# A change to a kernel

A Trainium2 kernel in raw Bass. Each change is traced through the code before it is run; then its result is given, and at the end why.

## The inputs

From the reference program:

~~~python
kernel_name = 'mk_lm_tower_d1_tok_ids512_r4_d8cc5d'
~~~

The reference program's inputs, by name, type and shape:

~~~text
x: int32 [32, 256]
L0_tok_emb_table: float32 [125, 128]
L0_tok_conv_w: float32 [128, 4, 2]
L0_attn_Wq: float32 [128, 128]
L0_attn_Wk: float32 [128, 128]
L0_attn_Wv: float32 [128, 128]
L0_attn_rel_pos_bias: float32 [1, 8, 127]
L0_ffn_gate_weight: float32 [16, 128]
L0_ffn_w1: float32 [16, 512, 128]
L0_ffn_w2: float32 [16, 128, 512]
~~~

## The kernel

This version passes the check below. Parts that the changes do not touch are left out, as marked.

~~~python
from contextlib import ExitStack
import concourse.bass as bass
from concourse import mybir
# ... lines 4 to 9 stand in the diff
P = 128
BATCH, T, D = 32, 256, 128
NT = T // P
TILES = BATCH * NT
H, HD = 8, 16
VW = 32
# ... lines 16 to 19 left out
E, F = 16, 512
TOP_K = 2
CAP = BATCH * T + P
ZERO_ROW = E * CAP
BLOCKS = -(-(BATCH * T * TOP_K // P + E - 1) // 4) * 4
EPS = 1e-5
# ... lines 26 to 37 stand in the diff
    for s in range(FIRST_STEP, LAST_STEP + 1):
        step(lambda d: Batch(s + d))
def wait(eng, semaphore, count):
    if not isinstance(count, int) or count > 0:
        eng.wait_ge(semaphore, count)
def tower_kernel(nc, x, emb, conv_w, wq, wk, wv, rel_bias, gate_w, w1, w2, out):
    with ExitStack() as ctx:
        def sb(name, shape, dt=F32):
            return ctx.enter_context(nc.sbuf_tensor(name, shape, dt))
# ... lines 47 to 58 left out
        minus_sel = sb("minus_sel", [P, H, P], BF16)
        group_mask = sb("group_mask", [P, P])
        tile_mask = sb("tile_mask", [P, 8])
        vocab_i = sb("vocab_i", [P, 1], I32)
# ... lines 63 to 69 stand in the diff
        w_nat = sb("w_nat", [P, 3, P])
        gate_nat = sb("gate_nat", [E, D])
        emb_nat = sb("emb_nat", [VOCAB, D])
# ... lines 73 to 88 left out
        bias = bias_flat.rearrange("p (h u) -> p h u", h=H)
# ... lines 90 to 94 left out
        tok = [sb(f"tok{i}", [P, T], I32) for i in range(2)]
        onehot = [sb(f"onehot{i}", [P, 1 + T]) for i in range(2)]
        hres = sb("hres", [P, TILES, D])
        stats = [sb(f"stats{i}", [P, NT, 6]) for i in range(2)]
        moments = [sb(f"moments{i}", [P, NT, 2]) for i in range(2)]
        var_eps = [sb(f"var_eps{i}", [P, NT]) for i in range(2)]
        rstd = [sb(f"rstd{i}", [P, NT]) for i in range(2)]
        xn = [sb(f"xn{i}", [P, NT, D]) for i in range(2)]
# ... lines 103 to 110 stand in the diff
        maxT = [sb(f"maxT{i}", [P, T], BF16) for i in range(2)]
        probs = sb("probs", [P, H, NT * T])
        oT = sb("oT", [P, 2 * T])
        o_rec = sb("o_rec", [P, NT * H])
        o_norm = sb("o_norm", [P, NT, D])
        stats2 = sb("stats2", [P, NT, 6])
        moments2 = sb("moments2", [P, NT, 2])
        var_eps2 = sb("var_eps2", [P, NT])
        rstd2 = sb("rstd2", [P, NT])
# ... lines 120 to 129 stand in the diff
        slot = sb("slot", [P, NT, E])
        slot_of = sb("slot_of", [P, TOP_K, NT, E])
        slot_f = sb("slot_f", [P, TOP_K * NT])
        slot_i = [sb(f"slot_i{i}", [P, TOP_K * NT], I32) for i in range(2)]
        gap_all = sb("gap_all", [P, TILES])
        chosen_all = sb("chosen_all", [P, TOP_K, TILES, E], BF16)
        sums = scored[:, :, :, :].rearrange("p a h t -> p (a h t)")
        hidden = [probs[:, i, :] for i in range(2)]
# ... lines 138 to 157 left out
        share = sb("share", [P, TOP_K, TILES])
        gates_k = probs[:, 4:8, :].rearrange("p a (k t e) -> p (a k) (t e)", k=1, e=E).rearrange(
            "p (k a) (t e) -> p k (a t) e", k=TOP_K, e=E)
# ... lines 161 to 167 stand in the diff
        ps_val = pb("ps_val")
        bank_a, bank_b, bank_c = pb("bank_a"), pb("bank_b"), pb("bank_c")
        emb_ps, xnT_ps = bank_a[:, 0:T], bank_a[:, T:2 * T]
        v_ps, w1_ps = bank_a[:, 0:T], bank_a[:, T:2 * T]
        qk_ps = bank_b[:, :]
        o_ps = bank_b[:, :]
        xn2T_ps = bank_c[:, 0:T]
        max_ps = bank_c[0:2 * H, T:T + P].bitcast(BF16)
        logit_ps = bank_c[:, 384:384 + NT * E]
        rank_ps = bank_c[:, 416:416 + NT * E]
        up_ps = ps_score + ps_turn
        turn_ps = [bank_a[:, 0:P], bank_b[:, 0:P]]
        names = """plan_done padded block_turned result_done stored sums_zero gap_exp_done gate_mm gateT_done up_mm
# ... lines 181 to 244 stand in the diff
            sp.wait_ge(S["plan_done"], 1)
            with sp.Fori(0, E) as e:
                end = sp.value_load(end_i[0:1, bass.ds(e, 1)], min_val=0, max_val=ZERO_ROW - P)
                sp.dma_start(expert_rows[bass.ds(end, P), :], zeros[:, :]).then_inc(S["padded"], 16)
            sp.wait_ge(S["zero_row_out"], 16)
            sp.wait_ge(S["padded"], 16 * E)
            sp.wait_ge(S["val_mm"], 2 * BATCH)
            sp.wait_ge(S["plan_done"], 2)
            def load(quad, u):
                k = 4 * quad + u
                wait(sp, S["block_turned"], k - 3)
                row = sp.value_load(plan_i[0:1, bass.ds(k, 1)], min_val=0, max_val=ZERO_ROW)
                sp.dma_start(block_rows[u], expert_rows[bass.ds(row, P), :]).then_inc(block_in[u], 16)
# ... lines 258 to 263 left out
            for i in range(TILES // 4):
                sp.wait_ge(S["result_done"], i + 1)
                sp.dma_start(out_v[:, 4 * i:4 * i + 4, :], hres[:, 4 * i:4 * i + 4, :]).then_inc(S["stored"], 16)
            sp.wait_ge(S["stored"], 16 * (TILES // 4))
        def finish_gpsimd(g):
            g.wait_ge(S["scored_dve"], NT * H * BATCH)
            g.dma_start(w2_nat[:, :, :], w2.rearrange("e d f -> d e f")).then_inc(S["w2_in"], 16)
# ... lines 271 to 277 stand in the diff
                act.copy(gateT_all[:, 4 * i:4 * i + 4, :].rearrange("p g t -> p (g t)"), bank[:, :]).then_inc(
                    S["gateT_done"], 1)
            def silu(quad, u):
# ... lines 281 to 289 left out
        def finish_vector(v):
            done = 0
            def link(ins):
                nonlocal done
                done += 1
                ins.then_inc(S["plan_dve"], 1)
                v.wait_ge(S["plan_dve"], done)
            v.wait_ge(S["count_mm"], 1)
            link(v.tensor_copy(counts[:, :], bank_c[:, 0:E]))
            v.tensor_tensor(end_i[:, :], counts[:, :], region[:, :], ALU.add).then_inc(S["plan_done"], 1)
# ... lines 300 to 319 left out
            v.wait_ge(S["turned_mm"], H * BATCH)
            v.memset(sums[:, 0:E * F // 2], 0.0).then_inc(S["sums_zero"], 1)
            v.wait_ge(S["gap_exp_done"], 1)
            v.wait_ge(S["chosen_kept"], BATCH)
            v.wait_ge(S["val_mm"], 2 * BATCH)
# ... lines 325 to 330 left out
            v.tensor_tensor(gates[:, :, :], gates_k[:, 0, :, :], gates_k[:, 1, :, :], ALU.add).then_inc(
# ... lines 332 to 337 left out
            def add_hidden(quad, u):
# ... lines 339 to 343 left out
                v.tensor_tensor(here, here, hidden[u % 2], ALU.add).then_inc(S["summed"], 1)
# ... lines 345 to 369 left out
            v.tensor_tensor(y_block[:, :, :], bank_c[:, 0:P].unsqueeze(1).broadcast_to([P, 8, D]),
                            tile_mask[:, :].unsqueeze(2).broadcast_to([P, 8, D]), ALU.mult).then_inc(
                S["y_block_done"], 1)
            for i in range(TILES // 4):
                v.wait_ge(S["mix_mm"], i + 1)
                here = hres[:, 4 * i:4 * i + 4, :].rearrange("p t d -> p (t d)")
                v.tensor_tensor(here, here, up_ps[i % 4][:, :], ALU.add).then_inc(S["result_done"], 1)
        def finish_tensor(pe):
            pe.wait_ge(S["count_pool"], COUNT * BATCH)
            pe.wait_ge(S["slot_dve"], SLOT * BATCH)
            pe.matmul(bank_c[:, 0:E], onesb[:, :], before[BATCH % 2][:, 0, :], start=True, stop=True).then_inc(
# ... lines 381 to 386 left out
            pe.wait_ge(S["v_done"], BATCH)
            pe.wait_ge(S["w1_done"], BATCH)
            pe.wait_ge(S["o_norm_done"], BATCH)
# ... lines 390 to 396 left out
            pe.wait_ge(S["exp_done"], H * BATCH)
# ... lines 398 to 426 left out
            pe.transpose(bank_c[:, 0:P], y_wide[:, :, :].rearrange("p t e -> p (t e)"), ident[:, :]).then_inc(
# ... lines 428 to 437 left out
        def _(sp):
            sp.dma_start(w_nat[:, 0, :], wq).then_inc(S["weights_in"], 16)
            sp.dma_start(w_nat[:, 1, :], wk).then_inc(S["weights_in"], 16)
            sp.dma_start(w_nat[:, 2, :], wv).then_inc(S["weights_in"], 16)
            sp.dma_start(gate_nat[:, :], gate_w).then_inc(S["weights_in"], 16)
            sp.dma_start(emb_nat[:, :], emb).then_inc(S["weights_in"], 16)
            sp.dma_start(conv_nat[:, :, :], conv_w).then_inc(S["small_in"], 16)
            with nc.allow_non_contiguous_dma(reason="a 4 KB table, once"):
                sp.dma_start(bias_t[:, :], rel_bias[0].rearrange("h r -> r h")).then_inc(S["small_in"], 16)
            sp.wait_ge(S["bias_row"], 3)
            sp.dma_start(bias_rows[:, :], bias_ext[:, :]).then_inc(S["bias_in"], 16)
            sp.wait_ge(S["bias_in"], 16)
# ... lines 450 to 456 stand in the diff
                    sp.dma_start(tok[b.par][:, :], row.partition_broadcast(P)).then_inc(tok_in[b.par], 16)
                    wait(sp, S["w1_mm"], b.n - 1)
                    rows = w1.rearrange("e f d -> (e f) d")[bass.ds(b.n * 2 * P, 2 * P), :]
                    sp.dma_start(w1_in[b.par][:, :, :], rows.rearrange("(t p) d -> p t d", p=P)).then_inc(
                        w1_loaded[b.par], 16)
# ... lines 462 to 467 stand in the diff
                            sp.dma_start(stack[b.par][i * HD:(i + 1) * HD, side, :, :],
                                         qk_part[b.par][:, side, part, :]).then_inc(stacked[b.par], 16)
            run_steps(sp, step)
            finish_sync(sp)
        @block.gpsimd
        def _(g):
            done = 0
            def tick(ins):
                nonlocal done
                done += 1
                ins.then_inc(S["const_pool"], 1)
# ... lines 479 to 505 left out
            tick(g.tensor_copy(expert_f[:, :], expert_i[:, :]))
            tick(g.affine_select(out=earlier[:, :], in_=earlier[:, :], compare_op=ALU.is_gt, fill=0.0,
                                 base=0, pattern=[[1, P]], channel_multiplier=-1))
            tick(g.affine_select(out=tile_mask[:, :], in_=tile_mask[:, :], compare_op=ALU.is_ge, fill=0.0,
                                 base=0, pattern=[[-E, 8]], channel_multiplier=1))
            made()
            tick(g.affine_select(out=minus_sel[:, :, :], in_=minus_sel[:, :, :], compare_op=ALU.not_equal,
# ... lines 513 to 519 stand in the diff
            g.wait_ge(S["const_dve"], DVE_CONSTANTS)
            g.dma_start(expert_rows[ZERO_ROW:ZERO_ROW + P, :], zeros[:, :]).then_inc(S["zero_row_out"], 16)
            def step(at):
                b = at(0)
                if b.live:
                    g.wait_ge(S["scored_dve"], NT * H * b.n + NT * H)
                    wait(g, S["max_mm"], b.n - 1)
                    m, parts = row_max[b.par], max_parts[b.par]
                    g.tensor_copy(parts[:, :, 0:H], m[:, :, :]).then_inc(S["max_split"], 1)
                    g.wait_ge(S["max_split"], 2 * b.n + 1)
                    g.tensor_tensor(parts[:, :, H:2 * H], m[:, :, :], parts[:, :, 0:H], ALU.subtract).then_inc(
                        S["max_split"], 1)
                b = at(4)
                if b.live:
                    g.wait_ge(S["stat_dve"], STAT * b.n + STAT)
                    g.tensor_scalar(var_eps[b.par][:, :], moments[b.par][:, :, 1], EPS, None, ALU.add).then_inc(
                        S["rstd_pool"], 1)
                    g.wait_ge(S["rstd_pool"], 2 * b.n + 1)
                    g.tensor_tensor(rstd[b.par][:, :], var_eps[b.par][:, :], minus_half[:, :], ALU.pow).then_inc(
                        S["rstd_pool"], 1)
                b = at(3)
                if b.live:
                    full, part = qk_full[b.par], qk_part[b.par]
                    g.wait_ge(S["part1_done"], b.n + 1)
                    g.wait_ge(S["full_done"], b.n + 1)
# ... lines 545 to 553 stand in the diff
                if b.live:
                    g.wait_ge(S["route_dve"], ROUTE * b.n + ROUTE)
                    keep = chosen_all[:, :, bass.ds(NT * b.n, NT), :]
                    g.tensor_copy(keep, chosen[b.par][:, :, :, :]).then_inc(S["chosen_kept"], 1)
                    wait(g, S["rank_mm"], b.n)
                    wait(g, S["count_pool"], COUNT * b.n)
                    cur, nxt, m = before[b.par], before[1 - b.par], mask[b.par]
# ... lines 561 to 582 stand in the diff
                        for t in range(NT):
                            c = k * NT + t
                            g.indirect_dma_start(expert_rows[0:ZERO_ROW, :],
                                                 bass.IndirectOffsetOnAxis(slot_i[b.par][:, c:c + 1], 0),
                                                 xn2[b.par][:, t, :], None).then_inc(scattered[b.par], 16)
# ... lines 588 to 590 left out
        def _(act):
            flat = bias_flat
            for i in range(1, 6, 2):
                act.wait_ge(S["bias_ps"], i + 1)
                bank = (bank_a, bank_b, bank_c)[i % 3]
                act.copy(flat[:, i * 512:(i + 1) * 512], bank[:, :]).then_inc(S["bias_done"], 1)
            def step(at):
                def exp(b, h):
                    if b.live:
                        act.wait_ge(S["turned_mm"], H * b.n + h + 1)
                        wait(act, S["val_mm"], 2 * b.n - 1 + h // 4)
                        act.activation(probs[:, h, :], ps_turn[h % 2][:, :], ACT.Exp).then_inc(S["exp_done"], 1)
                b = at(4)
                if b.live:
                    act.wait_ge(S["embed_mm"], b.n + 1)
                    if at(3).live:
                        act.wait_ge(S["xnT_mm"], at(3).n + 1)
                    h = hres[:, bass.ds(NT * b.n, NT), :].rearrange("p t d -> p (t d)")
                    act.activation(h, emb_ps, ACT.Relu).then_inc(S["relu_done"], 1)
                b = at(3)
                if b.live:
                    act.wait_ge(S["xnT_mm"], b.n + 1)
                    wait(act, S["v_mm"], b.n - 1)
                    act.copy(xnT[b.par][:, :], xnT_ps).then_inc(S["xnT_done"], 1)
                exp(at(-1), 6)
                b = at(0)
                if b.live:
                    act.wait_ge(S["max_mm"], b.n + 1)
                    wait(act, S["turned_mm"], H * b.n - H)
                    act.copy(maxT[b.par][0:2 * H, :], max_ps).then_inc(S["maxT_done"], 1)
                exp(at(-1), 7)
                b = at(3)
                if b.live:
                    act.wait_ge(S["qk_mm"], b.n + 1)
                    wait(act, stacked[b.par], 32 * len(TERMS) * b.half)
                    act.copy(qk_part[b.par][:, :, 0, :], qk_ps.rearrange("p (s t) -> p s t", s=2)).then_inc(
# ... lines 627 to 630 left out
                if b.live:
                    act.wait_ge(S["val_mm"], 2 * b.n + 2)
                    wait(act, S["o_mm"], b.n)
                    act.copy(oT[:, :], ps_val[:, :]).then_inc(S["oT_done"], 1)
                b = at(4)
                exp(at(0), 2)
                if b.live:
                    act.wait_ge(S["w1_mm"], b.n + 1)
                    act.copy(w1T[:, bass.ds(2 * P * b.n, 2 * P)], w1_ps).then_inc(S["w1_done"], 1)
# ... lines 640 to 649 stand in the diff
            finish_scalar(act)
        @block.vector
        def _(v):
# ... lines 653 to 665 stand in the diff
                tap = conv_nat[:, :, k].unsqueeze(1).broadcast_to([P, P // GROUP, GROUP])
                v.tensor_tensor(conv_wide[:, k, :].rearrange("p (g c) -> p g c", c=GROUP),
                                group_mask[:, :].rearrange("p (g c) -> p g c", c=GROUP), tap, ALU.mult).then_inc(
                    S["setup_dve"], 1)
            v.wait_ge(S["setup_pe"], 1)
            for i in range(2):
                v.tensor_scalar(wqkT[:, i, :].rearrange("p (d h) -> p d h", h=H),
                                bank_a[:, i * P:(i + 1) * P].rearrange("p (h d) -> p d h", h=H),
                                HD ** -0.5 if i == 0 else 1.0, None, ALU.mult).then_inc(S["setup_dve"], 1)
# ... lines 675 to 685 left out
            v.tensor_copy(bias_ext[:, 0:lead], rev[:, 0:1].broadcast_to([H, lead])).then_inc(S["bias_row"], 1)
            tail = 512 - lead - NREL
            v.tensor_copy(bias_ext[:, 512 - tail:512], rev[:, NREL - 1:NREL].broadcast_to([H, tail])).then_inc(
                S["bias_row"], 1)
            flat = bias_flat
            for i in range(0, 6, 2):
                v.wait_ge(S["bias_ps"], i + 1)
                bank = (bank_a, bank_b, bank_c)[i % 3]
# ... lines 694 to 786 stand in the diff
        def _(pe):
            pe.wait_ge(S["const_pool"], POOL_CONSTANTS)
            pe.wait_ge(S["weights_in"], 80)
            for i in range(3):
                pe.transpose(bank_a[:, i * P:(i + 1) * P], w_nat[:, i, :], ident[:, :])
# ... lines 792 to 817 left out
            pe.wait_ge(S["const_dve"], DVE_CONSTANTS)
            def step(at):
                def score(h):
                    b = at(1)
                    if b.live:
                        if h == 0:
                            pe.wait_ge(stacked[b.par], 32 * len(TERMS) * b.half + 32 * len(TERMS))
                        wait(pe, S["scored_dve"], NT * (H * b.n + h - 1))
                        st = stack[b.par]
                        for t in range(NT):
                            mm = pe.matmul(ps_score[h % 2][:, t * T:(t + 1) * T], st[:, 0, h, t * P:(t + 1) * P],
                                           st[:, 1, h, :], start=True, stop=True)
                        mm.then_inc(S["scores_mm"], 1)
                def turn(b, h):
                    if not b.live:
                        return
                    wait(pe, S["exp_done"], H * b.n + h - 1)
                    pe.wait_ge(S["scored_dve"], NT * (H * b.n + h + 1))
                    bank = ps_turn[h % 2]
                    for j in range(NT):
                        for t in range(NT):
                            pe.matmul(bank[:, j * T + t * P:j * T + (t + 1) * P],
                                      scored[:, b.par, h, t * T + j * P:t * T + (j + 1) * P], ident[:, :],
                                      start=(j + t == 0), stop=False, is_transpose=True, skip_group_check=True)
                    if h == 0:
                        pe.wait_ge(S["maxT_done"], b.n + 1)
                    pe.matmul(bank[:, :].rearrange("p (j t) -> p j t", j=NT), minus_sel[:, h, :],
                              maxT[b.par][:, :].unsqueeze(1).broadcast_to([P, NT, T]),
                              start=False, stop=True, skip_group_check=True).then_inc(S["turned_mm"], 1)
                def values(b, group):
# ... lines 848 to 861 stand in the diff
                if b.live:
                    pe.wait_ge(S["onehot_done"], b.n + 1)
                    wait(pe, S["v_done"], b.n - 1)
                    wait(pe, S["w1_done"], b.n)
                    for t in range(NT):
# ... lines 867 to 872 left out
                if b.live:
                    pe.wait_ge(S["xn_done"], NT * b.n + NT)
                    wait(pe, S["v_done"], b.n)
                    pe.wait_ge(S["w1_done"], b.n + 1)
                    for t in range(NT):
                        mm = pe.transpose(xnT_ps[:, t * P:(t + 1) * P], xn[b.par][:, t, :], ident[:, :])
                    mm.then_inc(S["xnT_mm"], 1)
                score(0)
                turn(at(-1), 6)
                b = at(0)
                if b.live:
                    pe.wait_ge(S["max_split"], 2 * b.n + 2)
                    if at(-3).live:
                        wait(pe, S["slot_dve"], SLOT * at(-3).n + 1)
                    for t in range(NT):
                        mm = pe.transpose(max_ps[:, t * P:(t + 1) * P], max_parts[b.par][:, t, :], identb[:, :])
                    mm.then_inc(S["max_mm"], 1)
                score(1)
                turn(at(-1), 7)
                b = at(3)
                if b.live:
                    pe.wait_ge(S["xnT_done"], b.n + 1)
                    prev = at(-2)
                    if prev.live:
                        pe.wait_ge(S["o_norm_done"], prev.n + 1)
                    for side in range(2):
                        mm = pe.matmul(qk_ps[:, side * T:(side + 1) * T], wqkT[:, side, :], xnT[b.par][:, :],
                                       start=True, stop=True)
                    mm.then_inc(S["qk_mm"], 1)
                score(2)
                turn(at(0), 0)
                b = at(-2)
                if b.live:
                    pe.wait_ge(S["xn2_done"], NT * b.n + NT)
                    if at(0).live:
                        pe.wait_ge(S["maxT_done"], at(0).n + 1)
                    for t in range(NT):
                        mm = pe.transpose(xn2T_ps[:, t * P:(t + 1) * P], xn2[b.par][:, t, :], ident[:, :])
                    mm.then_inc(S["xn2T_mm"], 1)
                values(at(-1), 1)
                b = at(-2)
                if b.live:
                    pe.wait_ge(S["xn2T_done"], b.n + 1)
                    for t in range(NT):
                        mm = pe.matmul(logit_ps[:, t * E:(t + 1) * E], xn2T[:, t * P:(t + 1) * P], gateT[:, :],
                                       start=True, stop=True)
                    mm.then_inc(S["logit_mm"], 1)
# ... lines 920 to 922 left out
                if b.live:
                    pe.wait_ge(w1_loaded[b.par], 16 * b.half + 16)
# ... lines 925 to 930 left out
                    mm.then_inc(S["w1_mm"], 1)
# ... lines 932 to 934 left out
                if b.live:
                    pe.wait_ge(S["oT_done"], b.n + 1)
                    other = at(3)
                    if other.live:
                        pe.wait_ge(S["part1_done"], other.n + 1)
                        pe.wait_ge(S["full_done"], other.n + 1)
# ... lines 941 to 949 left out
                if b.live:
                    other = at(4)
                    if other.live:
                        pe.wait_ge(S["w1_done"], other.n + 1)
# ... lines 954 to 956 left out
                    mm.then_inc(S["v_mm"], 1)
# ... lines 958 to 960 left out
                if b.live:
                    pe.wait_ge(S["route_dve"], ROUTE * b.n + ROUTE)
                    pe.wait_ge(S["count_pool"], COUNT * b.n + 1)
# ... lines 964 to 968 left out
                    mm.then_inc(S["rank_mm"], 1)
# ... lines 970 to 991 left out
~~~

## The check

Each version is built for the chip and then run in the instruction-level simulator with its race detector on. The run must end, and the outputs must be finite and agree with the reference within bounds. A version can fail by a data race, a semaphore race, a deadlock, NaN or inf, wrong values, a read of memory that it has not written, or a refusal by the build. The simulator fills memory that was never written with NaN and refuses most reads of bytes that still belong to an earlier tile.

## Change 1, to the kernel above

~~~diff
--- before.py
+++ after.py
@@ -4,6 +4,7 @@
 F32 = mybir.dt.float32
 BF16 = mybir.dt.bfloat16
 I32 = mybir.dt.int32
+U32 = mybir.dt.uint32
 ALU = mybir.AluOpType
 ACT = mybir.ActivationFunctionType
 AX = mybir.AxisListType
@@ -26,12 +27,13 @@
 LOW = -3.0e38
 TERMS = [(0, 0), (0, 1), (1, 0), (1, 1), (0, 2), (2, 0)]
 KROWS = len(TERMS) * HD
-POOL_CONSTANTS, DVE_CONSTANTS = 24, 12
-FIRST_STEP, LAST_STEP = -4, BATCH + 1
+POOL_CONSTANTS, DVE_CONSTANTS = 23, 16
+FIRST_STEP, LAST_STEP = -5, BATCH + 2
 class Batch:
     def __init__(self, n):
         self.n = n
         self.par = n % 2
+        self.quarter = n % 4
         self.half = n // 2
         self.live = 0 <= n < BATCH
 def run_steps(eng, step):
@@ -63,7 +65,6 @@
         vocab_f = sb("vocab_f", [P, 1])
         expert_i = sb("expert_i", [P, E], I32)
         expert_f = sb("expert_f", [P, E])
-        falling = sb("falling", [P, E])
         region = sb("region", [P, E])
         minus_half = sb("minus_half", [P, NT])
         zeros = sb("zeros", [P, P])
@@ -103,8 +104,7 @@
         xnT = [sb(f"xnT{i}", [P, T]) for i in range(2)]
         qk_rest = sb("qk_rest", [P, 2, T])
         qk_part = [sb(f"qk_part{i}", [P, 2, 3, T], BF16) for i in range(2)]
-        v_raw = [sb(f"v_raw{i}", [P, NT, H, HD]) for i in range(2)]
-        v_op = [sb(f"v_op{i}", [P, NT, H, VW]) for i in range(2)]
+        v_op = [sb(f"v_op{i}", [P, NT, H, VW]) for i in range(4)]
         scored = sb("scored", [P, 2, H, NT * T])
         row_max = [sb(f"row_max{i}", [P, NT, H]) for i in range(2)]
         max_parts = [sb(f"max_parts{i}", [P, NT, 2 * H], BF16) for i in range(2)]
@@ -120,10 +120,8 @@
         xn2 = [sb(f"xn2_{i}", [P, NT, D]) for i in range(2)]
         xn2T = sb("xn2T", [P, T])
         logits = sb("logits", [P, NT, E])
-        logits2 = sb("logits2", [P, NT, E])
-        hit = sb("hit", [P, NT, E])
-        top = sb("top", [P, TOP_K, NT])
-        pick = sb("pick", [P, TOP_K, NT])
+        largest = sb("largest", [P, NT, 8])
+        largest_at = sb("largest_at", [P, NT, 8], U32)
         chosen = [sb(f"chosen{i}", [P, TOP_K, NT, E]) for i in range(2)]
         mask = [sb(f"mask{i}", [P, NT, E], BF16) for i in range(2)]
         before = [sb(f"before{i}", [P, NT, E], BF16) for i in range(2)]
@@ -161,7 +159,7 @@
         gates = sb("gates", [P, TILES, E])
         gateT_all = probs[:, 3:5, :].rearrange("p a (g t) -> p (a g) t", t=P)
         yT = sb("yT", [P, E])
-        y_wide = sb("y_wide", [P, 8, E])
+        y_wide = w_nat[:, 0, :].rearrange("p (a e) -> p a e", a=8)
         y_block = gates[:, :, :].rearrange("p (t a) e -> p t (a e)", t=8)
         ps_score = [pb(f"ps_score{i}") for i in range(2)]
         ps_turn = [pb(f"ps_turn{i}") for i in range(2)]
@@ -181,64 +179,71 @@
         summed silu_done plan_dve plan_ready plan_mm count_mm gates_done blockT_done spread_mm y_done y_wide_done y_mm
         y_block_done mix_mm weights_in small_in bias_in bias_row bias_wide const_pool const_dve setup_pe setup_dve table_done
         bias_ps bias_done w2_in zero_row_out onehot_done embed_mm relu_done stat_dve rstd_pool xn_done xnT_mm xnT_done
-        w1_mm w1_done qk_mm part1_done full_done split_pool v_mm v_done v_op_done scores_mm scored_dve
+        w1_mm w1_done qk_mm part1_done full_done split_pool part2_done v_mm v_done scores_mm scored_dve
         max_split max_mm maxT_done turned_mm exp_done val_mm oT_done o_mm o_chain o_norm_done hres_done
-        ln2_dve rstd2_pool xn2_done xn2T_mm xn2T_done logit_mm route_dve chosen_kept count_pool rank_mm slot_dve""".split()
+        ln2_dve rstd2_pool xn2_done xn2T_mm xn2T_done logit_mm route_dve gap_done chosen_kept count_pool rank_mm slot_dve""".split()
         S = {n: sem(n) for n in names}
         tok_in = [sem(f"tok_in{i}") for i in range(2)]
         w1_loaded = [sem(f"w1_loaded{i}") for i in range(2)]
         scattered = [sem(f"scattered{i}") for i in range(2)]
         block_in = [sem(f"block_in{i}") for i in range(4)]
         stacked = [sem(f"stacked{i}") for i in range(2)]
-        STAT, RSTD, SPLIT, OCH, LN2, RSTD2, ROUTE, COUNT, SLOT = 4, 4, 3, 2, 4, 2, 14, 2, 4
-        def route(v, b):
+        STAT, SPLIT, LN2, RSTD2, ROUTE, COUNT, SLOT = 4, 2, 4, 2, 8, 2, 4
+        def route_logits(v, b):
+            if b.live:
+                v.wait_ge(S["logit_mm"], b.n + 1)
+                v.tensor_copy(logits[:, :, :].rearrange("p t e -> p (t e)"), logit_ps).then_inc(S["route_dve"], 1)
+        def route_largest(v, b):
+            if b.live:
+                v.wait_ge(S["route_dve"], ROUTE * b.n + 1)
+                for t in range(NT):
+                    v.max(largest[:, t, :], logits[:, t, :]).then_inc(S["route_dve"], 1)
+        def route_index(v, b):
+            if b.live:
+                v.wait_ge(S["route_dve"], ROUTE * b.n + 1 + NT)
+                for t in range(NT):
+                    v.max_index(largest_at[:, t, :], largest[:, t, :], logits[:, t, :]).then_inc(S["route_dve"], 1)
+        def route_choice(v, b):
+            if b.live:
+                v.wait_ge(S["route_dve"], ROUTE * b.n + 1 + 2 * NT)
+                wait(v, S["chosen_kept"], b.n - 1)
+                wait(v, S["slot_dve"], SLOT * b.n - SLOT)
+                for k in range(TOP_K):
+                    at = largest_at[:, :, k:k + 1].broadcast_to([P, NT, E])
+                    ex = expert_f[:, :].unsqueeze(1).broadcast_to([P, NT, E])
+                    v.tensor_tensor(chosen[b.par][:, k, :, :], ex, at, ALU.is_equal).then_inc(S["route_dve"], 1)
+                v.tensor_tensor(gap_all[:, bass.ds(NT * b.n, NT)].unsqueeze(2), largest[:, :, 1:2],
+                                largest[:, :, 0:1], ALU.subtract).then_inc(S["gap_done"], 1)
+        def route_mask(v, b):
+            if b.live:
+                v.wait_ge(S["route_dve"], ROUTE * b.n + 1 + 2 * NT + TOP_K)
+                v.wait_ge(S["gap_done"], b.n + 1)
+                wait(v, S["rank_mm"], b.n - 1)
+                wait(v, S["count_pool"], COUNT * b.n - COUNT)
+                v.tensor_tensor(mask[b.par][:, :, :], chosen[b.par][:, 0, :, :], chosen[b.par][:, 1, :, :],
+                                ALU.add).then_inc(S["route_dve"], 1)
+        def place(v, b, stage):
             if not b.live:
                 return
-            count = 0
-            def link(ins):
-                nonlocal count
-                count += 1
-                ins.then_inc(S["route_dve"], 1)
-                v.wait_ge(S["route_dve"], ROUTE * b.n + count)
-            falls = falling[:, :].unsqueeze(1).broadcast_to([P, NT, E])
-            v.wait_ge(S["logit_mm"], b.n + 1)
-            wait(v, S["chosen_kept"], b.n - 1)
-            wait(v, S["rank_mm"], b.n - 1)
-            wait(v, S["count_pool"], COUNT * b.n - COUNT)
-            wait(v, S["slot_dve"], SLOT * b.n)
-            link(v.tensor_copy(logits[:, :, :].rearrange("p t e -> p (t e)"), logit_ps))
-            src = logits
-            for k in range(TOP_K):
-                best = top[:, k, :].unsqueeze(2).broadcast_to([P, NT, E])
-                first = pick[:, k, :].unsqueeze(2).broadcast_to([P, NT, E])
-                link(v.tensor_reduce(top[:, k, :], src[:, :, :], AX.X, ALU.max))
-                link(v.tensor_tensor(hit[:, :, :], src[:, :, :], best, ALU.is_equal))
-                link(v.tensor_tensor(hit[:, :, :], hit[:, :, :], falls, ALU.mult))
-                link(v.tensor_reduce(pick[:, k, :], hit[:, :, :], AX.X, ALU.max))
-                link(v.tensor_tensor(chosen[b.par][:, k, :, :], falls, first, ALU.is_equal))
-                if k == 0:
-                    link(v.scalar_tensor_tensor(out=logits2[:, :, :], in0=chosen[b.par][:, 0, :, :], scalar=LOW,
-                                                in1=logits[:, :, :], op0=ALU.mult, op1=ALU.add))
-                    src = logits2
-            link(v.tensor_tensor(gap_all[:, bass.ds(NT * b.n, NT)], top[:, 1, :], top[:, 0, :], ALU.subtract))
-            link(v.tensor_tensor(mask[b.par][:, :, :], chosen[b.par][:, 0, :, :], chosen[b.par][:, 1, :, :], ALU.add))
-            assert count == ROUTE
-        def place(v, b):
-            if not b.live:
-                return
-            v.wait_ge(S["rank_mm"], b.n + 1)
-            wait(v, scattered[b.par], 16 * TOP_K * NT * b.half)
-            v.tensor_tensor(slot[:, :, :], rank_ps.rearrange("p (t e) -> p t e", e=E),
-                            region[:, :].unsqueeze(1).broadcast_to([P, NT, E]), ALU.add).then_inc(S["slot_dve"], 1)
-            v.wait_ge(S["slot_dve"], SLOT * b.n + 1)
-            v.tensor_tensor(slot_of[:, :, :, :], chosen[b.par][:, :, :, :],
-                            slot[:, :, :].unsqueeze(1).broadcast_to([P, TOP_K, NT, E]), ALU.mult).then_inc(
-                S["slot_dve"], 1)
-            v.wait_ge(S["slot_dve"], SLOT * b.n + 2)
-            v.tensor_reduce(slot_f[:, :], slot_of[:, :, :, :].rearrange("p k t e -> p (k t) e"), AX.X,
-                            ALU.add).then_inc(S["slot_dve"], 1)
-            v.wait_ge(S["slot_dve"], SLOT * b.n + 3)
-            v.tensor_copy(slot_i[b.par][:, :], slot_f[:, :]).then_inc(S["slot_dve"], 1)
+            if stage == 0:
+                v.wait_ge(S["rank_mm"], b.n + 1)
+                wait(v, S["slot_dve"], SLOT * b.n)
+                v.tensor_tensor(slot[:, :, :], rank_ps.rearrange("p (t e) -> p t e", e=E),
+                                region[:, :].unsqueeze(1).broadcast_to([P, NT, E]), ALU.add).then_inc(
+                    S["slot_dve"], 1)
+            if stage == 1:
+                v.wait_ge(S["slot_dve"], SLOT * b.n + 1)
+                v.tensor_tensor(slot_of[:, :, :, :], chosen[b.par][:, :, :, :],
+                                slot[:, :, :].unsqueeze(1).broadcast_to([P, TOP_K, NT, E]), ALU.mult).then_inc(
+                    S["slot_dve"], 1)
+            if stage == 2:
+                v.wait_ge(S["slot_dve"], SLOT * b.n + 2)
+                v.tensor_reduce(slot_f[:, :], slot_of[:, :, :, :].rearrange("p k t e -> p (k t) e"), AX.X,
+                                ALU.add).then_inc(S["slot_dve"], 1)
+            if stage == 3:
+                v.wait_ge(S["slot_dve"], SLOT * b.n + 3)
+                wait(v, scattered[b.par], 16 * TOP_K * NT * b.half)
+                v.tensor_copy(slot_i[b.par][:, :], slot_f[:, :]).then_inc(S["slot_dve"], 1)
         def finish_sync(sp):
             for i in range(2):
                 sp.wait_ge(scattered[i], 16 * TOP_K * TILES // 2)
@@ -271,7 +276,7 @@
             g.wait_ge(S["turned_mm"], H * BATCH)
             g.memset(sums[:, E * F // 2:E * F], 0.0).then_inc(S["sums_zero"], 1)
         def finish_scalar(act):
-            act.wait_ge(S["route_dve"], ROUTE * BATCH)
+            act.wait_ge(S["gap_done"], BATCH)
             act.activation(gap_exp[:, :], gap_all[:, :], ACT.Exp).then_inc(S["gap_exp_done"], 1)
             for i, bank in enumerate((bank_a, bank_b)):
                 act.wait_ge(S["gate_mm"], i + 1)
@@ -450,7 +455,7 @@
             shifted = bass.AP(bias_rows, 0, [[1, P], [512, H], [1, BIASW]])
             sp.dma_start(probs[:, :, 0:BIASW], shifted).then_inc(S["bias_wide"], 16)
             def step(at):
-                b = at(4)
+                b = at(5)
                 if b.live:
                     wait(sp, S["onehot_done"], b.n - 1)
                     row = x[bass.ds(b.n, 1), :]
@@ -462,6 +467,7 @@
                 b = at(3)
                 if b.live:
                     sp.wait_ge(S["split_pool"], SPLIT * b.n + SPLIT)
+                    sp.wait_ge(S["part2_done"], b.n + 1)
                     wait(sp, S["scores_mm"], H * b.n - H)
                     for i, (pq, pk) in enumerate(TERMS):
                         for side, part in ((0, pq), (1, pk)):
@@ -513,7 +519,6 @@
                                  fill=-1.0, base=-H, pattern=[[-1, H], [0, P]], channel_multiplier=1))
             tick(g.affine_select(out=tile_mask[:, :], in_=tile_mask[:, :], compare_op=ALU.is_ge, fill=0.0,
                                  base=E - 1, pattern=[[E, 8]], channel_multiplier=-1))
-            tick(g.tensor_scalar(falling[:, :], expert_f[:, :], -1.0, float(E), ALU.mult, ALU.add))
             tick(g.tensor_scalar(region[:, :], expert_f[:, :], float(CAP), None, ALU.mult))
             made()
             assert done == POOL_CONSTANTS
@@ -545,9 +550,7 @@
                     wait(g, S["split_pool"], SPLIT * b.n)
                     g.tensor_tensor(qk_rest[:, :, :], full[:, :, :], part[:, :, 0, :], ALU.subtract).then_inc(
                         S["split_pool"], 1)
-                    g.wait_ge(S["split_pool"], SPLIT * b.n + 1)
-                    g.tensor_copy(part[:, :, 1, :], qk_rest[:, :, :]).then_inc(S["split_pool"], 1)
-                    g.wait_ge(S["split_pool"], SPLIT * b.n + 2)
+                    g.wait_ge(S["part2_done"], b.n + 1)
                     g.tensor_tensor(part[:, :, 2, :], qk_rest[:, :, :], part[:, :, 1, :], ALU.subtract).then_inc(
                         S["split_pool"], 1)
                 b = at(-2)
@@ -561,22 +564,14 @@
                     g.tensor_tensor(cur[:, 1, :], cur[:, 0, :], m[:, 0, :], ALU.add).then_inc(S["count_pool"], 1)
                     g.wait_ge(S["count_pool"], COUNT * b.n + 1)
                     g.tensor_tensor(nxt[:, 0, :], cur[:, 1, :], m[:, 1, :], ALU.add).then_inc(S["count_pool"], 1)
-                b = at(1)
-                if b.live:
-                    g.wait_ge(S["v_done"], b.n + 1)
-                    wait(g, S["val_mm"], 2 * b.n - 2)
-                    g.tensor_copy(v_op[b.par][:, :, :, 0:HD], v_raw[b.par][:, :, :, :]).then_inc(S["v_op_done"], 1)
                 b = at(-1)
                 if b.live:
-                    g.wait_ge(S["o_norm_done"], b.n + 1)
-                    h = hres[:, bass.ds(NT * b.n, NT), :]
-                    g.tensor_tensor(h, h, o_norm[:, :, :], ALU.add).then_inc(S["hres_done"], 1)
                     g.wait_ge(S["ln2_dve"], LN2 * b.n + LN2)
                     g.tensor_scalar(var_eps2[:, :], moments2[:, :, 1], EPS, None, ALU.add).then_inc(S["rstd2_pool"], 1)
                     g.wait_ge(S["rstd2_pool"], RSTD2 * b.n + 1)
                     g.tensor_tensor(rstd2[:, :], var_eps2[:, :], minus_half[:, :], ALU.pow).then_inc(
                         S["rstd2_pool"], 1)
-                b = at(-2)
+                b = at(-3)
                 if b.live:
                     g.wait_ge(S["slot_dve"], SLOT * b.n + SLOT)
                     for k in range(TOP_K):
@@ -640,10 +635,14 @@
                 exp(at(0), 3)
                 b = at(3)
                 if b.live:
+                    act.wait_ge(S["split_pool"], SPLIT * b.n + 1)
+                    act.copy(qk_part[b.par][:, :, 1, :], qk_rest[:, :, :]).then_inc(S["part2_done"], 1)
+                b = at(3)
+                if b.live:
                     act.wait_ge(S["v_mm"], b.n + 1)
-                    wait(act, S["v_op_done"], b.n - 1)
-                    act.copy(v_raw[b.par][:, :, :, :].rearrange("p t h d -> p (t h d)"), v_ps).then_inc(
-                        S["v_done"], 1)
+                    wait(act, S["val_mm"], 2 * b.n - 6)
+                    act.copy(v_op[b.quarter][:, :, :, 0:HD],
+                             v_ps.rearrange("p (t h d) -> p t h d", t=NT, d=HD)).then_inc(S["v_done"], 1)
                 exp(at(0), 4)
                 exp(at(0), 5)
             run_steps(act, step)
@@ -653,13 +652,13 @@
             v.memset(zeros[:, :], 0.0).then_inc(S["const_dve"], 1)
             v.memset(onesf[:, :], 1.0).then_inc(S["const_dve"], 1)
             v.memset(onesb[:, :], 1.0).then_inc(S["const_dve"], 1)
-            for i in range(2):
+            for i in range(4):
                 v.memset(v_op[i][:, :, :, HD + 1:VW], 0.0).then_inc(S["const_dve"], 1)
                 v.memset(v_op[i][:, :, :, HD:HD + 1], 1.0).then_inc(S["const_dve"], 1)
+            for i in range(2):
                 v.memset(maxT[i][:, :], 0.0).then_inc(S["const_dve"], 1)
                 v.memset(onehot[i][:, 0:1], 0.0).then_inc(S["const_dve"], 1)
             v.memset(before[0][:, 0, :], 0.0).then_inc(S["const_dve"], 1)
-            assert DVE_CONSTANTS == 12
             v.wait_ge(S["small_in"], 32)
             v.wait_ge(S["const_pool"], POOL_CONSTANTS)
             for k in range(CONTEXT):
@@ -694,93 +693,110 @@
                 v.tensor_copy(flat[:, i * 512:(i + 1) * 512], bank[:, :]).then_inc(S["bias_done"], 1)
             v.wait_ge(S["bias_done"], 6)
             def step(at):
-                def score(h):
+                def score(h, t):
                     b = at(1)
                     if b.live:
-                        v.wait_ge(S["scores_mm"], H * b.n + h + 1)
-                        wait(v, S["turned_mm"], H * b.n - 2 * H + h + 1)
-                        if h == 0:
-                            wait(v, S["max_split"], 2 * b.n - 2)
-                        for t in range(NT):
-                            u = P - P * t
-                            v.tensor_tensor_reduce(scored[:, b.par, h, t * T:(t + 1) * T],
-                                                   ps_score[h % 2][:, t * T:(t + 1) * T], bias[:, h, u:u + T],
-                                                   1.0, LOW, ALU.add, ALU.max,
-                                                   row_max[b.par][:, t, h:h + 1]).then_inc(S["scored_dve"], 1)
+                        if t == 0:
+                            v.wait_ge(S["scores_mm"], H * b.n + h + 1)
+                            wait(v, S["turned_mm"], H * b.n - 2 * H + h + 1)
+                            if h == 0:
+                                wait(v, S["max_split"], 2 * b.n - 2)
+                        u = P - P * t
+                        v.tensor_tensor_reduce(scored[:, b.par, h, t * T:(t + 1) * T],
+                                               ps_score[h % 2][:, t * T:(t + 1) * T], bias[:, h, u:u + T],
+                                               1.0, LOW, ALU.add, ALU.max,
+                                               row_max[b.par][:, t, h:h + 1]).then_inc(S["scored_dve"], 1)
+                def tile_of(b, t):
+                    return hres[:, bass.ds(NT * b.n + t, 1), :].rearrange("p t d -> p (t d)")
+                score(0, 0)
+                place(v, at(-3), 0)
+                score(0, 1)
                 b = at(4)
                 if b.live:
                     v.wait_ge(tok_in[b.par], 16 * b.half + 16)
                     wait(v, S["embed_mm"], b.n - 1)
                     v.tensor_scalar(onehot[b.par][:, 1:1 + T], tok[b.par][:, :], float(VOCAB - 1), vocab_f[:, 0:1],
                                     ALU.min, ALU.is_equal).then_inc(S["onehot_done"], 1)
-                score(0)
-                score(1)
-                b = at(-2)
-                if b.live:
-                    v.wait_ge(S["xn2T_mm"], b.n + 1)
-                    wait(v, S["logit_mm"], b.n)
-                    v.tensor_copy(xn2T[:, :], xn2T_ps).then_inc(S["xn2T_done"], 1)
+                place(v, at(-3), 1)
+                score(1, 0)
+                place(v, at(-3), 2)
+                score(1, 1)
+                place(v, at(-3), 3)
+                score(2, 0)
+                score(2, 1)
                 b = at(3)
                 if b.live:
                     v.wait_ge(S["part1_done"], b.n + 1)
                     wait(v, S["split_pool"], SPLIT * b.n - SPLIT)
                     v.tensor_copy(qk_full[b.par][:, :, :].rearrange("p s t -> p (s t)"), qk_ps).then_inc(
                         S["full_done"], 1)
-                score(2)
+                b = at(-2)
+                if b.live:
+                    v.wait_ge(S["xn2T_mm"], b.n + 1)
+                    wait(v, S["logit_mm"], b.n)
+                    v.tensor_copy(xn2T[:, :], xn2T_ps).then_inc(S["xn2T_done"], 1)
+                score(3, 0)
                 b = at(4)
                 if b.live:
                     v.wait_ge(S["relu_done"], b.n + 1)
                     wait(v, S["xn_done"], NT * b.n - NT)
                     for t in range(NT):
-                        h = hres[:, bass.ds(NT * b.n + t, 1), :].rearrange("p t d -> p (t d)")
-                        v.bn_stats(stats[b.par][:, t, :], h).then_inc(S["stat_dve"], 1)
-                    for t in range(NT):
-                        v.wait_ge(S["stat_dve"], STAT * b.n + 1 + t)
+                        v.bn_stats(stats[b.par][:, t, :], tile_of(b, t)).then_inc(S["stat_dve"], 1)
+                score(3, 1)
+                if b.live:
+                    v.wait_ge(S["stat_dve"], STAT * b.n + NT)
+                    for t in range(NT):
                         v.bn_aggr(moments[b.par][:, t, :], stats[b.par][:, t, :]).then_inc(S["stat_dve"], 1)
-                score(3)
-                b = at(4)
+                score(4, 0)
+                route_logits(v, at(-2))
+                score(4, 1)
+                route_largest(v, at(-2))
+                score(5, 0)
+                route_index(v, at(-2))
                 if b.live:
                     v.wait_ge(S["rstd_pool"], 2 * b.n + 2)
                     wait(v, S["xnT_mm"], b.n - 1)
                     for t in range(NT):
-                        h = hres[:, bass.ds(NT * b.n + t, 1), :].rearrange("p t d -> p (t d)")
-                        v.tensor_scalar(xn[b.par][:, t, :], h, moments[b.par][:, t, 0:1], rstd[b.par][:, t:t + 1],
-                                        ALU.subtract, ALU.mult).then_inc(S["xn_done"], 1)
-                score(4)
-                route(v, at(-2))
-                score(5)
+                        v.tensor_scalar(xn[b.par][:, t, :], tile_of(b, t), moments[b.par][:, t, 0:1],
+                                        rstd[b.par][:, t:t + 1], ALU.subtract, ALU.mult).then_inc(S["xn_done"], 1)
+                score(5, 1)
+                route_choice(v, at(-2))
                 b = at(-1)
                 if b.live:
                     v.wait_ge(S["o_mm"], b.n + 1)
                     o = o_ps.rearrange("p (c w) -> p c w", w=VW)
                     wait(v, S["o_norm_done"], b.n)
                     v.reciprocal(o_rec[:, :].unsqueeze(2), o[:, :, HD:HD + 1]).then_inc(S["o_chain"], 1)
+                route_mask(v, at(-2))
+                score(6, 0)
+                if b.live:
                     v.wait_ge(S["o_chain"], b.n + 1)
                     wait(v, S["hres_done"], b.n)
                     v.tensor_tensor(o_norm[:, :, :].rearrange("p t (h d) -> p (t h) d", d=HD), o[:, :, 0:HD],
                                     o_rec[:, :].unsqueeze(2).broadcast_to([P, NT * H, HD]), ALU.mult).then_inc(
                         S["o_norm_done"], 1)
-                score(6)
-                place(v, at(-2))
-                b = at(-1)
+                score(6, 1)
+                if b.live:
+                    v.wait_ge(S["o_norm_done"], b.n + 1)
+                    h = hres[:, bass.ds(NT * b.n, NT), :]
+                    v.tensor_tensor(h, h, o_norm[:, :, :], ALU.add).then_inc(S["hres_done"], 1)
+                score(7, 0)
                 if b.live:
                     v.wait_ge(S["hres_done"], b.n + 1)
                     wait(v, S["xn2_done"], NT * b.n)
                     for t in range(NT):
-                        h = hres[:, bass.ds(NT * b.n + t, 1), :].rearrange("p t d -> p (t d)")
-                        v.bn_stats(stats2[:, t, :], h).then_inc(S["ln2_dve"], 1)
-                    for t in range(NT):
-                        v.wait_ge(S["ln2_dve"], LN2 * b.n + 1 + t)
+                        v.bn_stats(stats2[:, t, :], tile_of(b, t)).then_inc(S["ln2_dve"], 1)
+                score(7, 1)
+                if b.live:
+                    v.wait_ge(S["ln2_dve"], LN2 * b.n + NT)
+                    for t in range(NT):
                         v.bn_aggr(moments2[:, t, :], stats2[:, t, :]).then_inc(S["ln2_dve"], 1)
-                score(7)
-                if b.live:
                     v.wait_ge(S["rstd2_pool"], RSTD2 * b.n + RSTD2)
                     wait(v, scattered[b.par], 16 * TOP_K * NT * b.half)
                     wait(v, S["xn2T_mm"], b.n - 1)
                     for t in range(NT):
-                        h = hres[:, bass.ds(NT * b.n + t, 1), :].rearrange("p t d -> p (t d)")
-                        v.tensor_scalar(xn2[b.par][:, t, :], h, moments2[:, t, 0:1], rstd2[:, t:t + 1],
-                                        ALU.subtract, ALU.mult).then_inc(S["xn2_done"], 1)
+                        v.tensor_scalar(xn2[b.par][:, t, :], tile_of(b, t), moments2[:, t, 0:1],
+                                        rstd2[:, t:t + 1], ALU.subtract, ALU.mult).then_inc(S["xn2_done"], 1)
             run_steps(v, step)
             finish_vector(v)
         @block.tensor
@@ -848,14 +864,14 @@
                     if not b.live:
                         return
                     pe.wait_ge(S["exp_done"], H * b.n + 4 * group + 4)
-                    pe.wait_ge(S["v_op_done"], b.n + 1)
+                    pe.wait_ge(S["v_done"], b.n + 1)
                     if group == 0:
                         wait(pe, S["oT_done"], b.n)
                     for j in range(NT):
                         for q in range(4):
                             h = 4 * group + q
                             mm = pe.matmul(ps_val[VW * q:VW * (q + 1), group * T:(group + 1) * T],
-                                           v_op[b.par][:, j, h, :], probs[:, h, j * T:(j + 1) * T],
+                                           v_op[b.quarter][:, j, h, :], probs[:, h, j * T:(j + 1) * T],
                                            start=(j == 0), stop=(j == NT - 1))
                     mm.then_inc(S["val_mm"], 1)
                 b = at(4)
~~~

### Trace

1. The diff, hunk by hunk.
 - U32 is added.
 - POOL_CONSTANTS goes 24 to 23 and DVE_CONSTANTS 12 to 16. Steps run from -5 to BATCH+2, and `Batch.quarter` is new.
 - `falling` goes. `v_raw` goes and `v_op` becomes four buffers.
 - `logits2`, `hit`, `top` and `pick` give way to `largest` and `largest_at` (uint32).
 - `y_wide` becomes a view of `w_nat[:, 0, :]`.
 - Semaphores: `part2_done` and `gap_done` are new and `v_op_done` goes. SPLIT is 2 and ROUTE is 8.
 - `route` is split into five functions and `place` into four stages.
 - The final Exp on ScalarE waits on `gap_done`.
 - SP loads tokens at `at(5)`, and stacking also waits on `part2_done`.
 - GpSimd loses the second-part copy, the `v_op` copy and the `hres` add. Its scatter moves to `at(-3)`.
 - ScalarE gains the copy into `qk_part[:, :, 1, :]` and writes `v_op` directly.
 - The VectorE memsets change in number, and its step is reordered so that `score(h, t)` is interleaved with other work.
 - TensorE `values` waits on `v_done` and reads `v_op[b.quarter]`.

2. Constants. VectorE issues 3 memsets (`zeros`, `onesf`, `onesb`), 4×2 for `v_op`, 2×2 for `maxT` and `onehot`, and 1 for `before`. That is 16, equal to DVE_CONSTANTS. GpSimd loses one `tick`, so 23 agrees with the assert. Closed.

3. Routing. `route_dve` gets 1 + 2 + 2 + 2 + 1 = 8 per batch, equal to ROUTE. `v.max` takes rows of 16, and `max_index` waits for `ROUTE * b.n + 1 + NT`, after both maxima. `is_equal` compares `expert_f` with a uint32 operand; the Trainium skill says VectorE converts integers to fp32, exact below 2^24, and the indices are 0 to 15. `route_mask` waits on both choices and on `gap_done`, so `largest` and `largest_at` are free for the next batch. Closed.

4. `v_op`. ScalarE writes columns 0 to 15 after `wait(act, S["val_mm"], 2 * b.n - 6)`. Batch b-4 ends at `val_mm` 2(b-4)+2 = 2b-6, so four buffers are covered. VectorE memsets the other columns, and TensorE waits for `const_dve` before stepping. Closed.

5. The split of q and k. GpSimd writes `qk_rest` (split 2n+1), ScalarE waits for that and raises `part2_done`, and GpSimd waits `part2_done` n+1 before the third part. The next `qk_rest` write follows that wait on the same queue, so the ScalarE read has finished. SP waits on both semaphores. Closed.

6. Tokens and one-hot. SP loads batch s+5 at step s after `wait(sp, S["onehot_done"], b.n - 1)`, so batch b-2 has released `tok[b.par]`. VectorE still makes the one-hot at `at(4)`, but its place in the step has changed. The new step begins:
 `score(0, 0)`, `place(v, at(-3), 0)`, `score(0, 1)`, and only then `b = at(4)` with `onehot_done`.
 Before the change, the one-hot came ahead of every score. Question: does TensorE need that one-hot before it can issue score 0?

7. TensorE's step is printed in the needed part. It begins `b = at(4)`, `if b.live:`, `pe.wait_ge(S["onehot_done"], b.n + 1)`. Then come the embedding matmuls, then the `xnT` transposes, and only after these `score(0)`. That `score(0)` raises `scores_mm` for `at(1)`. Lines 867 to 872 are left out, but they stand after the blocking wait, so nothing in them can release it.

8. First trips by hand.
 - Step -5: `at(4)` = -1 and `at(1)` = -4, both dead. SP loads batch 0.
 - Step -4: `at(4)` = 0 is live and `at(1)` = -3 is dead. VectorE's scores emit nothing, so the one-hot is made and `onehot_done` reaches 1. TensorE's wait for 1 passes.
 - Step -3: batch 1, `onehot_done` reaches 2. `at(1)` = -2 is dead.
 - Step -2: batch 2, `onehot_done` reaches 3. `at(1)` = -1 is dead.
 - Step -1: `at(4)` = 3 and `at(1)` = 0, both live. TensorE starts with `pe.wait_ge(onehot_done, 4)`. VectorE starts with `score(0, 0)`, whose `t == 0` branch does `v.wait_ge(scores_mm, H * 0 + 0 + 1)`, that is 1.

9. Can either wait be met? `scores_mm` is raised only by TensorE's `score`, and the first live one is `score(0)` of step -1, behind the wait for 4. `onehot_done` is raised only by VectorE's `tensor_scalar` at `at(4)`; its fourth raise stands behind `score(0, 0)` and `score(0, 1)`, hence behind the wait for `scores_mm` 1. The Trainium skill (PSUM page) gives VectorE a strict FIFO. Its TensorE page lets only LDWEIGHTS be pulled ahead, with matmuls in program order. Neither queue can pass its own wait, so each waits for the other. This cycle holds on every schedule; more buffers for tokens or an earlier token load do not touch it.

10. Could an earlier obstacle stop the run first? Steps -4 to -2 need relu, statistics, rstd, `xnT`, qk and the split. For batch 0 these run `relu_done`, `stat_dve` and GpSimd's rstd in step -4, then `qk_mm`, `part1_done`, `full_done`, `split_pool`, `part2_done` and stacking in step -3. In those steps GpSimd's `at(0)`, `at(-1)`, `at(-2)` and `at(-3)` parts are dead. The printed waits there are met in order.

11. Bank C at the tail. In mid steps, the max transposes wait for `SLOT * at(-3).n + 1`, which guards the `rank_ps` read of `place` stage 0. At step 32, `at(0)` is dead. The `xn2T` transposes for batch 30 then wait only on `xn2_done`, raised on VectorE before `place` of batch 29. So VectorE reads `bank_c[:, 416:448]` while TensorE may write `bank_c[:, 0:256]`, with no printed wait between them. The Trainium skill states that TensorE against VectorE in one bank and quadrant collides even at disjoint columns. This is a possible second fault, but it lies in step 32, far past step -1.

12. Remaining places. `y_wide` reuses `w_nat`, whose q part is last read by the setup transposes, long before. The scatter at `at(-3)` waits on `slot_dve`, raised early in the same step, and VectorE's `xn2` write waits for that scatter, which GpSimd issues after rstd2. No cycle lies there.

13. Weighing. The bank C overlap is late. The cycle of step 9 is certain and is met at step -1, when the first score becomes live: TensorE waits for `onehot_done` 4 and VectorE for `scores_mm` 1. The forecast is a deadlock.

Verdict before the run: it deadlocks (chance of passing: 3 in 100).

### Result

The version deadlocked.

~~~text
DeadlockException: Deadlock detected!
simulate(): machine quiescent with 11 timeline(s) still parked — deadlock:
  Core 0: DVE waits for PE, PE waits for DVE.
  The program has branches, so an instruction said to be still to come may never run.
  Core 0: DVE is stuck at I-3761 (CustomDveAnt, kernel.py:705): scores_mm (Sem155) is 0 and must be >= 1. PE I-7402 (Matmult, kernel.py:844) would add 1, but comes 9 instructions after I-7390, where PE is stuck; 255 more instructions would add to it.
  Core 0: PE is stuck at I-7390 (EventSemaphore, just before kernel.py:884): onehot_done (Sem138) is 3 and must be >= 4. DVE I-3765 (TensorScalarPtr, kernel.py:718) would add 1, but comes 5 instructions after I-3761, where DVE is stuck; 28 more instructions would add to it.
  Core 0: SP is stuck at I-109 (EventSemaphore, just before kernel.py:474): split_pool (Sem151) is 4 and must be >= 6. PL I-955 (TensorTensor, kernel.py:551) would add 1, but comes 3 instructions after I-949, where PL is stuck; 59 more instructions would add to it.
  Core 0: PL
~~~

## Trying a fix

Steps 8 and 9 of the trace found this: PE lacks the fourth `onehot_done`, while DVE waits for `scores_mm` 1; the one-hot must precede `score(0, 0)`. Step 11's unguarded bank C read needs its own wait, before the `xn2T` transposes. The message's PL line is cut.

~~~diff
--- before.py
+++ after.py
@@ -709,7 +709,4 @@
                 def tile_of(b, t):
                     return hres[:, bass.ds(NT * b.n + t, 1), :].rearrange("p t d -> p (t d)")
-                score(0, 0)
-                place(v, at(-3), 0)
-                score(0, 1)
                 b = at(4)
                 if b.live:
@@ -718,4 +715,7 @@
                     v.tensor_scalar(onehot[b.par][:, 1:1 + T], tok[b.par][:, :], float(VOCAB - 1), vocab_f[:, 0:1],
                                     ALU.min, ALU.is_equal).then_inc(S["onehot_done"], 1)
+                score(0, 0)
+                place(v, at(-3), 0)
+                score(0, 1)
                 place(v, at(-3), 1)
                 score(1, 0)
@@ -921,4 +921,6 @@
                 if b.live:
                     pe.wait_ge(S["xn2_done"], NT * b.n + NT)
+                    if at(-3).live:
+                        wait(pe, S["slot_dve"], SLOT * at(-3).n + 1)
                     if at(0).live:
                         pe.wait_ge(S["maxT_done"], at(0).n + 1)
~~~

The one-hot at the head needs only tokens loaded a step earlier and older embeddings, so `onehot_done` 4 no longer depends on `scores_mm`. The new `slot_dve` wait needs `place` stage 0, which needs only PE's score 0 and the previous step's rank; in steps 32 and 33 it orders bank C. The left-out PE lines could still hide a cycle through `count_pool` and `part2_done`, but a pass is more likely. Chance of passing: 77 in 100.

The patched version passed the check.

The run confirms that the cycle is gone (not run on a chip). The patch cures it, giving up the one-hot's place behind the first scores; "must precede" is too strong: `score(0)` ahead of PE's one-hot wait, or the one-hot at `at(5)`, would also serve by the printed waits. "needs only PE's score 0" omits `turned_mm`, `max_split`, older `slot_dve` and the one-hot's `tok_in` and `embed_mm`, which now stand ahead of it; the rank's place was guessed from left-out lines. No run tested the bank C hunk alone.

## Why change 1 failed

The deciding rule comes from the code and the Trainium skill: a queue cannot pass its own wait (VectorE strict FIFO, matmuls in program order). The TensorE lines also stand in the passing kernel; there VectorE made the one-hot before `score(0)`, which broke the cycle. A chip would hang too, since the waits are ordinary semaphore waits (not run).

The trace in hindsight. The forecast was right. Steps 6 to 9 decided it and hold. Step 10 leaned in part on left-out lines; the result agrees, since the stuck SP wait is `split_pool` 4 of 6, which belongs to batch 2 in the same step -1. Step 11's overlap in `bank_c` rests on printed waits. The failing run stopped long before step 32, and the patched version has a wait against the overlap, so no run shows it. Steps 2 to 5 recount correctly: 16, 23, 8 and 2b-6.

To carry over. When work is reordered inside a software-pipelined step on one engine, list the waits that now stand ahead of each moved increment and follow each one to its producer, through other queues if need be. Start with the first step where both batches are live. No such producer may stand behind a wait for the moved increment.
